# A change to a kernel

A Trainium2 kernel in raw Bass. Each change is traced through the code before it is run; then its result is given, and at the end why.

## The inputs

From the reference program:

~~~python
kernel_name = 'mk_seq_preln_d1_jaxref_r8_2951e1'
_drawn_inputs = setup_inputs
def setup_inputs(seed: int=0):
    np.random.seed(seed)
    _w = jnp.asarray
    def _L0_attn_setup():
        import jax, jax.numpy as jnp
        import numpy as np
        DIM = 128
        HEADS = 16
        DIM_HEAD = 64
        SCALE = 16.0
        EPS = 1e-05
        def layernorm(x, g):
            mean = jnp.mean(x, axis=-1, keepdims=True)
            var = jnp.var(x, axis=-1, keepdims=True)
            return (x - mean) * jax.lax.rsqrt(var + EPS) * g
        def l2norm(t):
            return t / jnp.maximum(jnp.linalg.norm(t, axis=-1, keepdims=True), 1e-12)
        key = jax.random.key(seed)
        ks = jax.random.split(key, 5)
        inner = HEADS * DIM_HEAD
        x = jax.random.normal(ks[0], (2, 256, DIM), dtype=jnp.float32)
        Wq = jax.random.normal(ks[1], (inner, DIM), dtype=jnp.float32) * 0.02
        Wkv = jax.random.normal(ks[2], (2 * DIM_HEAD, DIM), dtype=jnp.float32) * 0.02
        Wout = jax.random.normal(ks[3], (DIM, inner), dtype=jnp.float32) * 0.02
        g1 = jnp.ones((DIM,), dtype=jnp.float32)
        g2 = jnp.ones((DIM,), dtype=jnp.float32)
        return {'x': x, 'g1': g1, 'Wq': Wq, 'Wkv': Wkv, 'Wout': Wout, 'g2': g2}
    _L0_attn_in = _L0_attn_setup()
    def _L0_ffn_setup():
        import jax, jax.numpy as jnp
        import numpy as np
        import math
        N_EXP = 8
        TOP_K = 2
        CAPACITY_FACTOR = 1.25
        def _capacity(num_tokens):
            cap = math.floor(TOP_K * CAPACITY_FACTOR * num_tokens / N_EXP)
            cap += cap % 2
            return int(cap)
        key = jax.random.key(seed)
        k1, k2, k3, k4 = jax.random.split(key, 4)
        B, C, d = (4, 128, 128)
        x = jax.random.normal(k1, (B, C, d), dtype=jnp.float32)
        w_g = jax.random.normal(k2, (d, N_EXP), dtype=jnp.float32) * 0.02
        c_fc = jax.random.normal(k3, (N_EXP, d, 4 * d), dtype=jnp.float32) * 0.02
        c_proj = jax.random.normal(k4, (N_EXP, 4 * d, d), dtype=jnp.float32) * 0.02
        return {'x': x, 'w_g': w_g, 'c_fc': c_fc, 'c_proj': c_proj}
    _L0_ffn_in = _L0_ffn_setup()
    _d = {'L0_attn_x': _L0_attn_in['x'], 'L0_attn_g1': _L0_attn_in['g1'], 'L0_attn_Wq': _L0_attn_in['Wq'], 'L0_attn_Wkv': _L0_attn_in['Wkv'], 'L0_attn_Wout': _L0_attn_in['Wout'], 'L0_attn_g2': _L0_attn_in['g2'], 'L0_ffn_w_g': _L0_ffn_in['w_g'], 'L0_ffn_c_fc': _L0_ffn_in['c_fc'], 'L0_ffn_c_proj': _L0_ffn_in['c_proj']}
    _x0 = _d['L0_attn_x']
    _d['L0_attn_x'] = jax.random.normal(jax.random.fold_in(jax.random.key(seed), 1), (8, 512, 128), dtype=_x0.dtype)
    del _x0
    return _d
def setup_inputs(seed=0):
    import zlib
    import numpy as np
    out = dict(_drawn_inputs(seed))
    spreads = {'L0_attn_g1': (1.0, 0.2), 'L0_attn_g2': (1.0, 0.2)}
    factors = {}
    for name, (base, spread) in spreads.items():
        noise = np.random.default_rng([zlib.crc32(name.encode()), seed]).standard_normal(out[name].shape)
        drawn = base * np.exp(spread * noise) if base else spread * noise
        out[name] = jnp.asarray(drawn.astype(out[name].dtype))
    for name, factor in factors.items():
        out[name] = (out[name] * factor).astype(out[name].dtype)
    return out
~~~

## The kernel

This version passes the check below. Parts that the changes do not touch are left out, as marked.

~~~python
from contextlib import ExitStack
import numpy as np
import concourse.bass as bass
from concourse import mybir
ALU = mybir.AluOpType
ACT = mybir.ActivationFunctionType
F32 = mybir.dt.float32
BF16 = mybir.dt.bfloat16
F32R = mybir.dt.float32r
U32 = mybir.dt.uint32
I32 = mybir.dt.int32
AX_X = mybir.AxisListType.X
P = 128
TOPK = 2
EPS = 1e-5
SCALE = 16.0
CAPACITY_FACTOR = 1.25
A_JOBS = {
    0: [[], [], ["xnT"]],
    1: [["kv"], [], ["q0"]],
    2: [["q1"], ["q2"], ["q3"]],
    3: [["q4"], ["q5"], ["q6"]],
    4: [["q7"], ["qT0"], ["qT1"]],
    5: [["qT2"], ["qT3"], []],
    6: [[], ["qT4"], ["qT5"]],
    7: [["qT6"], ["kT"], ["qT7"]],
}
Q_SUMS = {2: [0, 1], 3: [2, 3], 4: [4, 5, 6], 5: [7]}
Q_SCALES = {3: (0, {1: [0], 2: [1]}), 4: (0, {0: [2], 1: [3]}), 5: (1, {1: [0], 2: [1]}), 6: (1, {0: [2], 1: [3]})}
ORDER = ["xnT", "y0", "y1", "kv", "q0", "q1", "q2", "q3", "q4", "q5", "q6", "x1T", "q7", "qT0", "qT1",
         "logits", "qT2", "qT3", "ranks", "qT4", "qT5", "qT6", "kT", "qT7"]
OF_LAST = ("y0", "y1", "x1T", "logits", "ranks")
FIRST_ORDER = ["xnT", "kv"] + [f"q{j}" for j in range(8)] + [f"qT{p}" for p in range(7)] + ["kT", "qT7"]
ROOT_STEPS = 8
def build(nc, x, g1, wqT, wkvT, woT, g2, w_g, c_fc, c_proj, out):
    B, N, D = x.shape
    NT = N // P
    T = B * N
    HD = wqT.shape[1]
    DH = wkvT.shape[1] // 2
    H = HD // DH
    PAIRS = H // 2
    E = w_g.shape[1]
    F = c_fc.shape[2]
    FC = F // P
    CAP = int(TOPK * CAPACITY_FACTOR * T / E)
    CAP += CAP % 2
    CT = CAP // P
    GT = 2
    GR = CT // GT
    ROW = D + 2
    FAR = 1.0e6
    TINY_Q = (1e-12 / SCALE) ** 2
    TINY_K = 1e-24
    PADS = 16
    assert D == P and DH == 64 and NT == 4 and PAIRS == 8 and CT % GT == 0 and E % 2 == 0
    x_t = x.rearrange("b (t p) d -> b p t d", p=P)
# ... lines 58 to 60 left out
    dispatch = nc.dram_tensor("dispatch", [E * CAP, ROW], F32, kind="Internal").ap()
    combine = nc.dram_tensor("combine", [TOPK * T, D], F32, kind="Internal").ap()
# ... lines 63 to 66 left out
    with ExitStack() as ctx:
        def sb(name, shape, dt=F32):
            return ctx.enter_context(nc.sbuf_tensor(name, shape, dt))
        def ps(name, shape, dt=F32):
            return ctx.enter_context(nc.psum_tensor(name, shape, dt))
        def sem(name):
            return ctx.enter_context(nc.semaphore(name))
# ... lines 74 to 82 left out
        before = sb("before", [P, P], BF16)
# ... lines 84 to 112 left out
        sums = sb("sums", [P, N])
        den_inv = sb("den_inv", [P, N])
        probs = sb("probs", [P, 2, 2, 1280])
        oT = sb("oT", [P, PAIRS, N])
# ... lines 117 to 126 left out
        x1T = sb("x1T", [P, N])
# ... lines 128 to 164 left out
        (scores_ready, exp_done, masked, pv_ready, pv_out, den_ready, o_normed) = [sem(n) for n in (
            "scores_ready", "exp_done", "masked", "pv_ready", "pv_out", "den_ready", "o_normed")]
# ... lines 167 to 189 left out
        def bank(job):
            return rotating[ORDER.index(job) % 2]
        def past(n):
            return max(n, 0) if isinstance(n, int) else n
        def batches(eng, run):
            run(0, False, True)
            with eng.Fori(1, B - 1) as b:
                run(b, True, True)
            run(B - 1, True, False)
        def score_blocks(s):
            return {0: [(0, 0, 512, 0)], 1: [(1, 128, 384, 0), (3, 384, 128, 384)], 2: [(2, 256, 256, 0)]}[s]
        def prob_block(jt, it):
            return {0: it * P, 1: 512 + (it - 1) * P, 2: 1024 + (it - 2) * P, 3: 896}[jt]
        W_ITERS = E // 2
        GROUPS = 2 * GR
        def expert_pairs(eng, run):
            run(0)
            with eng.Fori(1, W_ITERS - 1) as m:
                run(m)
            run(W_ITERS - 1)
# ... lines 210 to 212 left out
        def _(sp):
# ... lines 214 to 222 left out
            def next_x(b):
                sp.wait_ge(xn_ready, past(b))
                sp.dma_start(x_in[:], x_t[b]).then_inc(x_loaded, 16)
            next_x(1)
            with sp.Fori(2, B) as b:
                next_x(b)
                sp.wait_ge(x1_ready, past(b - 1))
                sp.dma_start(x_res[:], x_t[b - 1]).then_inc(xres_loaded, 16)
            sp.wait_ge(x1_ready, past(B - 1))
            sp.dma_start(x_res[:], x_t[B - 1]).then_inc(xres_loaded, 16)
            def expert_loads(m, first):
                for u in range(2):
                    e = m * 2 + u
                    if not first:
                        sp.wait_ge(y2_ps, past(GROUPS * (m - 1) + GR * (u + 1)))
                    sp.dma_start(fc_sb[u][:], fc_t[e]).then_inc(w_loaded[u], 16)
                    sp.dma_start(proj_sb[u][:], proj_t[e]).then_inc(w_loaded[u], 16)
                    if first and u == 0:
                        sp.wait_ge(dispatched, PADS + 128 * B)
                    if not first:
                        sp.wait_ge(y2_ready, past(GROUPS * (m - 1) + GR * (u + 1)))
                    sp.dma_start(xt[u][:], dispatch_e[e]).then_inc(xt_loaded[u], 16)
            expert_loads(0, True)
# ... lines 246 to 259 left out
        def _(pool):
            nc.gpsimd.dma_start(g1_col[:], g1.rearrange("(p o) -> p o", o=1)).then_inc(g_in, 16)
            nc.gpsimd.dma_start(g2_row[:], g2.rearrange("(o d) -> o d", o=1).broadcast_to([P, D])).then_inc(g_in, 16)
            nc.gpsimd.memset(ident[:], 0.0).then_inc(pool_const, 1)
            nc.gpsimd.memset(before[:], 1.0).then_inc(pool_const, 1)
            nc.gpsimd.memset(ones[:], 1.0).then_inc(pool_const, 1)
            nc.gpsimd.iota(e_down[:], pattern=[[0, NT], [-1, E]], base=E, channel_multiplier=0,
                           allow_small_or_imprecise_dtypes=True).then_inc(pool_const, 1)
            nc.gpsimd.iota(token_id[:], pattern=[[P, NT]], base=0, channel_multiplier=1,
                           allow_small_or_imprecise_dtypes=True).then_inc(pool_const, 1)
            nc.gpsimd.memset(minus_half[:], -0.5).then_inc(pool_const, 1)
            pool.wait_ge(pool_const, 6)
            nc.gpsimd.affine_select(out=ident[:], in_=ident[:], compare_op=ALU.not_equal, fill=1.0, base=0,
                                    pattern=[[-1, P]], channel_multiplier=1).then_inc(consts_ready, 1)
            nc.gpsimd.affine_select(out=before[:], in_=before[:], compare_op=ALU.is_gt, fill=0.0, base=0,
                                    pattern=[[1, P]], channel_multiplier=-1).then_inc(consts_ready, 1)
            def keys_norm(n):
                pool.wait_ge(k_guarded, n + 1)
                nc.gpsimd.tensor_tensor(k_rn[:], k_ss[:], minus_half[:], ALU.pow).then_inc(k_root, 1)
                pool.wait_ge(k_root, n + 1)
                for a in range(2):
                    last = nc.gpsimd.tensor_tensor(k_two[:, :, a, :], kv_sb[:, :, 0:DH],
                                                   k_rn[:].unsqueeze(2).broadcast_to([P, NT, DH]), ALU.mult)
                last.then_inc(k_normed, 1)
            def keep_x1(b):
                pool.wait_ge(rows_ready, b + 1)
                nc.gpsimd.tensor_copy(x1_all[:, bass.ds(b * NT, NT), :], yn[:])
                nc.gpsimd.tensor_copy(rows[:, :, 1, 0:D], rows[:, :, 0, 0:D]).then_inc(x1_kept, 1)
            def q_scale(n, half, its):
                pool.wait_ge(q_root, ROOT_STEPS * (2 * n + half + 1))
                for it in its:
                    q = q_tok[:, it, half * 512:half * 512 + 512].rearrange("p (h d) -> p h d", d=DH)
                    nc.gpsimd.tensor_tensor(q, q, q_unit[:, half, it, :].unsqueeze(2).broadcast_to([P, 8, DH]),
                                            ALU.mult).then_inc(q_normed, 1)
            def causal(b, p, s):
                pool.wait_ge(exp_done, 24 * b + 3 * p + s + 1)
                pool.sem_inc(waits_apart, 1)
                for jt, i0, n, c in score_blocks(s):
                    v = probs[:, p % 2, :, 512 * s + c:512 * s + c + P]
                    last = nc.gpsimd.affine_select(out=v, in_=v, compare_op=ALU.is_ge, fill=0.0, base=0,
                                                   pattern=[[0, 2], [1, P]], channel_multiplier=-1)
                last.then_inc(masked, 1)
            def divide(b, p):
                pool.wait_ge(den_ready, 16 * b + 2 * p + 2)
                if p == 0:
                    pool.wait_ge(y_ps, past(2 * b))
                nc.gpsimd.tensor_tensor(oT[:, p, :], sums[:], den_inv[:], ALU.mult).then_inc(o_normed, 1)
            def dispatch_rows(b, parts):
                for i in parts:
                    if i == 0:
                        pool.wait_ge(slots_ready, b + 1)
                        pool.wait_ge(x1_kept, b + 1)
                        pool.wait_ge(dispatched, PADS + 128 * b)
                        pool.sem_inc(waits_apart, 1)
                    k, it = 1 - i // NT, i % NT
                    pool.indirect_dma_start(
                        out=dispatch, out_offset=bass.IndirectOffsetOnAxis(ap=slot_u[:, it, k:k + 1], axis=0),
                        in_=rows[:, it, k, :], in_offset=None, bounds_check=E * CAP - 1,
                        oob_is_err=False).then_inc(dispatched, 16)
            pool.wait_ge(memset_ready, 4)
            pool.dma_start(dispatch_init, pad_rows[:].rearrange("p q r -> p (q r)").unsqueeze(1).broadcast_to(
                [P, dispatch_init.shape[1], 4 * ROW])).then_inc(dispatched, 16)
            keys_norm(0)
            for half in range(2):
                q_scale(0, half, range(NT))
            def run(b, has_rows, has_next):
                for p in range(PAIRS):
                    for s in range(3):
                        causal(b, p, s)
                        if s == 2 and (p > 0 or not (isinstance(b, int) and b == 0)):
                            divide(*((b, p - 1) if p > 0 else (b - 1, 7)))
                        if has_next and p == 2 and s == 2:
                            keys_norm(b + 1)
                        if has_next and p in Q_SCALES and s in Q_SCALES[p][1]:
                            q_scale(b + 1, Q_SCALES[p][0], Q_SCALES[p][1][s])
                        if p == 5 and s == 0 and not (isinstance(b, int) and b == 0):
                            keep_x1(b - 1)
                        if has_rows and 3 * p + s < TOPK * NT:
                            dispatch_rows(b - 2, [3 * p + s])
            run(0, False, True)
            run(1, False, True)
            with pool.Fori(2, B - 1) as b:
                run(b, True, True)
            run(B - 1, True, False)
            divide(B - 1, 7)
            dispatch_rows(B - 2, range(TOPK * NT))
            keep_x1(B - 1)
            dispatch_rows(B - 1, range(TOPK * NT))
            pool.wait_ge(init_done, 16)
            def groups(m):
                for u in range(2):
                    pool.wait_ge(dest_ready, 2 * m + u + 1)
                    pool.sem_inc(waits_apart, 1)
                    for r in range(GR):
                        k = GR * u + r
                        pool.wait_ge(y2_ready, GROUPS * m + k + 1)
                        pool.sem_inc(waits_apart, 1)
                        for i in range(GT):
                            t = GT * r + i
                            pool.indirect_dma_start(
                                out=combine, out_offset=bass.IndirectOffsetOnAxis(ap=dest_u[u][:, t:t + 1], axis=0),
                                in_=y_sb[:, k % 2, i, :], in_offset=None, bounds_check=TOPK * T - 1,
                                oob_is_err=False).then_inc(sent[k % 2], 16)
            expert_pairs(pool, groups)
            for i in range(2):
                pool.wait_ge(sent[i], 16 * GT * W_ITERS * GR)
        @block.scalar
        def _(act):
            def q_copy(n, j):
                half, it = divmod(j, NT)
                act.wait_ge(q_ps, 8 * n + j + 1)
                act.wait_ge(qT_ps, past(8 * n))
                act.wait_ge(q_summed, past(8 * n))
                src = bank(f"q{j}")
                nc.scalar.copy(q_tok[:, it, half * 512:half * 512 + 512], src[:])
                nc.scalar.activation(q_sq[:, j, :], src[:], ACT.Square).then_inc(q_squared, 1)
            def qT_copy(n, p):
                act.wait_ge(qT_ps, 8 * n + p + 1)
                src = bank(f"qT{p}")
                nc.scalar.copy(qT[0:DH, p, 0, :], src[0:DH, :])
                nc.scalar.copy(qT[DH:P, p, 1, :], src[DH:P, :]).then_inc(qT_hi_ready, 1)
            def kv_copy(n):
                act.wait_ge(kv_ps, n + 1)
                act.wait_ge(k_normed, past(n))
                act.wait_ge(v_ready, past(n))
                nc.scalar.copy(kv_sb[:].rearrange("p t d -> p (t d)"), bank("kv")[:]).then_inc(kv_out, 1)
            def kT_copy(n):
                act.wait_ge(kT_ps, n + 1)
                act.wait_ge(scores_ready, past(24 * n))
                nc.scalar.copy(kT_hi[:], bank("kT")[:]).then_inc(kT_hi_ready, 1)
            def y_copy(b, i):
                act.wait_ge(y_ps, 2 * b + i + 1)
                nc.scalar.copy(y_tok[:, 2 * i:2 * i + 2, :].rearrange("p t d -> p (t d)"),
                               bank(f"y{i}")[:, 0:2 * D]).then_inc(y_copied, 1)
            def values_out(b, p, head):
                h = 16 * b + 2 * p + head
                act.wait_ge(pv_ready, h + 1)
                act.wait_ge(o_normed, past(8 * b + p))
                own = slice(head * DH, head * DH + DH)
                nc.scalar.copy(sums[own, :], pv[head][own, :]).then_inc(pv_out, 1)
            def x1T_copy(b):
                act.wait_ge(x1T_ps, b + 1)
                nc.scalar.copy(x1T[:], bank("x1T")[:]).then_inc(x1T_ready, 1)
            def a_job(n, job):
                if job == "kv":
                    kv_copy(n)
                elif job == "kT":
                    kT_copy(n)
                elif job.startswith("qT"):
                    qT_copy(n, int(job[2:]))
                elif job.startswith("q"):
                    q_copy(n, int(job[1:]))
            def jobs(n, p, place):
                for job in A_JOBS[p][place] if p in A_JOBS else []:
                    a_job(n, job)
            def exp(b, p, s):
                act.wait_ge(scores_ready, 24 * b + 3 * p + s + 1)
                act.wait_ge(pv_ready, past(16 * b + 2 * (p - 1)))
                n = (512, 512, 256)[s]
                c = 512 * s
                slot = (p + s) % 2
                nc.scalar.activation(probs[:, p % 2, :, c:c + n], scores[slot][:, :, 0:n], ACT.Exp,
                                     scale=SCALE).then_inc(exp_done, 1)
            def gap_exponential(b):
                act.wait_ge(gap_ready, b + 1)
                nc.scalar.activation(gap_exp[:], gap[:], ACT.Exp).then_inc(gap_exp_ready, 1)
            for job in FIRST_ORDER:
                a_job(0, job)
            def run(b, has_prev, has_next):
                for p in range(PAIRS):
                    pb, pp = (b, p - 1) if p >= 1 else (b - 1, 7)
                    has_values = p >= 1 or has_prev
                    exp(b, p, 0)
                    if p == 1 and has_prev:
                        y_copy(b - 1, 0)
                    exp(b, p, 1)
                    if p == 1 and has_prev:
                        y_copy(b - 1, 1)
                    if has_values:
                        values_out(pb, pp, 0)
                    if p == 4 and has_prev:
                        x1T_copy(b - 1)
                    if has_next:
                        jobs(b + 1, p, 0)
                    exp(b, p, 2)
                    if has_next:
                        jobs(b + 1, p, 1)
                    if has_values:
                        values_out(pb, pp, 1)
                    if has_next:
                        jobs(b + 1, p, 2)
                    if p == 5 and has_prev:
                        gap_exponential(b - 1)
            batches(act, run)
            for head in range(2):
                values_out(B - 1, 7, head)
            for i in range(2):
                y_copy(B - 1, i)
            x1T_copy(B - 1)
            gap_exponential(B - 1)
            def groups(m):
                for k in range(GROUPS):
                    g = GROUPS * m + k
                    act.wait_ge(h_ready, g + 1)
                    act.wait_ge(y2_ps, past(g - 1))
                    nc.scalar.activation(hT[:, k % 2], h_ps[k % 2], ACT.Gelu).then_inc(gelu_done, 1)
            expert_pairs(act, groups)
        @block.tensor
        def _(pe):
            def scores_step(b, p, s):
                g = 24 * b + 3 * p + s
                pe.wait_ge(exp_done, past(g - 1))
                if s == 0:
                    pe.wait_ge(qT_ready, 8 * b + p + 1)
                    if p == 0:
                        pe.wait_ge(kT_ready, b + 1)
                slot = scores[(p + s) % 2]
                for jt, i0, n, c in score_blocks(s):
                    for k_part in (kT_hi, kT_lo):
                        for head in range(2):
                            last = nc.tensor.matmul(slot[:, head, c:c + n], k_part[:, jt * P:jt * P + P],
                                                    qT[:, p, head, i0:i0 + n], start=(k_part is kT_hi),
                                                    stop=(k_part is kT_lo))
                last.then_inc(scores_ready, 1)
            def values(b, p, head):
                pe.wait_ge(den_ready, past(16 * b + 2 * p + head - 1))
                pe.wait_ge(masked, 24 * b + 3 * p + 3)
                if p == 0:
                    pe.wait_ge(v_ready, b + 1)
                sides = slice(DH, 3 * DH) if head == 0 else slice(0, 2 * DH)
                for jt in range(NT):
                    c = prob_block(jt, jt)
                    n = N - jt * P
                    last = nc.tensor.matmul(pv[head][:, jt * P:N], v_ones[:, jt, sides],
                                            probs[:, p % 2, head, c:c + n], start=(jt == 0), stop=(jt == NT - 1))
                last.then_inc(pv_ready, 1)
            def evacuated(job, n):
                for name, done, per_batch in (
                        ("qT", qT_ready, 8), ("q", q_squared, 8), ("y", y_copied, 2), ("x1T", x1T_ready, 1),
                        ("xnT", xnT_ready, 1), ("kv", kv_out, 1), ("kT", kT_ready, 1), ("logits", lg_ready, 1),
                        ("ranks", rank_out, 1)):
                    if job.startswith(name):
                        i = int(job[len(name):]) if per_batch > 1 else 0
                        first = 1 if name == "ranks" else 0
                        return done, per_batch * n + i + 1 + first
            def bank_user(job, b, has_prev, has_next):
                at = ORDER.index(job)
                for other in reversed(ORDER[at % 2:at:2]):
                    if has_prev if other in OF_LAST else has_next:
                        return evacuated(other, b - 1 if other in OF_LAST else b + 1)
                return evacuated(ORDER[-2 + at % 2], b)
            def first_bank_user(job):
                before = [o for o in FIRST_ORDER[:FIRST_ORDER.index(job)] if bank(o) is bank(job)]
                return evacuated(before[-1], 0) if before else None
            def transposes_in(tile_of, dst):
                for it in range(NT):
                    last = nc.tensor.transpose(dst[:, it * P:it * P + P], tile_of(it), ident[:])
                return last
            def a_job(n, job, free):
                dst = bank(job)
                if free is not None:
                    pe.wait_ge(*free)
                if job == "xnT":
                    pe.wait_ge(xn_ready, n + 1)
# ... lines 524 to 535 left out
                elif job.startswith("qT"):
                    p = int(job[2:])
                    pe.wait_ge(q_normed, 8 * n + (4 if p < 4 else 8))
                    transposes_in(lambda it: q_tok[:, it, p * P:p * P + P], dst).then_inc(qT_ps, 1)
                else:
# ... lines 541 to 544 left out
                    nc.tensor.matmul(dst[:], xnT_lo[:, tile], wq_hi[:, heads],
                                     start=False, stop=True).then_inc(q_ps, 1)
            def out_projection(b, i, free):
                pe.wait_ge(o_normed, 8 * b + 8)
                pe.wait_ge(*free)
                for t in range(2):
                    it = 2 * i + t
                    for c in range(PAIRS):
                        last = nc.tensor.matmul(bank(f"y{i}")[:, t * D:t * D + D], oT[:, c, it * P:it * P + P],
                                                wo_sb[:, c, :], start=(c == 0), stop=(c == PAIRS - 1))
                last.then_inc(y_ps, 1)
            def x1_transposes(b, free):
                pe.wait_ge(rows_ready, b + 1)
                pe.wait_ge(*free)
                transposes_in(lambda it: rows[:, it, 0, 0:D], bank("x1T")).then_inc(x1T_ps, 1)
            def router(b, free):
                pe.wait_ge(x1T_ready, b + 1)
                pe.wait_ge(*free)
                for it in range(NT):
                    last = nc.tensor.matmul(bank("logits")[:, it * E:it * E + E], x1T[:, it * P:it * P + P],
                                            wg_sb[:], start=True, stop=True)
                last.then_inc(lg_ps, 1)
            def ranks(b, free):
                pe.wait_ge(mask_ready, b + 1)
                pe.wait_ge(*free)
                W2 = TOPK * E
                m = mask[:].rearrange("p t k e -> p t (k e)")
                for it in range(NT + 1):
                    for jt in range(min(it + 1, NT)):
                        last = nc.tensor.matmul(bank("ranks")[:, it * W2:it * W2 + W2],
                                                before[:] if jt == it else ones[:], m[:, jt, :],
                                                start=(jt == 0), stop=(jt == min(it, NT - 1)))
                last.then_inc(rank_ps, 1)
            pe.wait_ge(consts_ready, 2)
            for job in FIRST_ORDER:
                if job == "kv":
                    pe.wait_ge(w_split, 2)
                a_job(0, job, first_bank_user(job))
            pe.wait_ge(wo_in, 16)
            pe.wait_ge(wg_in, 16)
            def run(b, has_prev, has_next):
                for p in range(PAIRS):
                    pb, pp = (b, p - 1) if p >= 1 else (b - 1, 7)
                    has_values = p >= 1 or has_prev
                    def jobs(place):
                        if has_next and p in A_JOBS:
                            for job in A_JOBS[p][place]:
                                a_job(b + 1, job, bank_user(job, b, has_prev, has_next))
                    def free(job):
                        return bank_user(job, b, has_prev, has_next)
                    scores_step(b, p, 0)
                    if p == 1 and has_prev:
                        out_projection(b - 1, 0, free("y0"))
                    scores_step(b, p, 1)
                    if p == 1 and has_prev:
                        out_projection(b - 1, 1, free("y1"))
                    if has_values:
                        values(pb, pp, 0)
                    if p == 4 and has_prev:
                        x1_transposes(b - 1, free("x1T"))
                    if p == 5 and has_prev:
                        router(b - 1, free("logits"))
                    if p == 6 and has_prev:
                        ranks(b - 1, free("ranks"))
                    jobs(0)
                    scores_step(b, p, 2)
                    jobs(1)
                    if has_values:
                        values(pb, pp, 1)
                    jobs(2)
            batches(pe, run)
            b = B - 1
            values(b, 7, 0)
            values(b, 7, 1)
            out_projection(b, 0, evacuated("ranks", b - 1))
            out_projection(b, 1, evacuated("ranks", b - 1))
            x1_transposes(b, evacuated("y1", b))
            router(b, evacuated("y1", b))
            ranks(b, evacuated("logits", b))
            banks = rotating
            def transposes(m, k):
                u, r = divmod(k, GR)
                if r == 0:
                    pe.wait_ge(xt_loaded[u], 16 * (m + 1))
                pe.wait_ge(xtT_ready, past(GROUPS * m + k - 1))
                for i in range(GT):
                    last = nc.tensor.transpose(banks[k % 2][:, i * P:i * P + P], xt[u][:, GT * r + i, 0:D], ident[:])
                last.then_inc(xtT_ps, 1)
            def up(m, k):
                u, r = divmod(k, GR)
                g = GROUPS * m + k
                if r == 0:
                    pe.wait_ge(w_loaded[u], 32 * (m + 1))
                pe.wait_ge(xtT_ready, g + 1)
                pe.wait_ge(gelu_done, past(g - 1))
                for c in range(FC):
                    last = nc.tensor.matmul(h_ps[k % 2][:, c, :], fc_sb[u][:, c * P:c * P + P], xtT[:, k % 2, :],
                                            start=True, stop=True)
                last.then_inc(h_ready, 1)
            def down(m, k):
                u = k // GR
                g = GROUPS * m + k
                pe.wait_ge(gelu_done, g + 1)
                pe.wait_ge(y2_ready, past(g - 1))
                for i in range(GT):
                    for c in range(FC):
                        last = nc.tensor.matmul(pv[k % 2][:, i * P:i * P + P], hT[:, k % 2, c, i * P:i * P + P],
                                                proj_sb[u][:, c, :], start=(c == 0), stop=(c == FC - 1))
                last.then_inc(y2_ps, 1)
            pe.wait_ge(rank_out, B + 1)
            transposes(0, 0)
            def groups(m):
                first = isinstance(m, int) and m == 0
                final = isinstance(m, int) and m == W_ITERS - 1
                for k in range(GROUPS):
# ... lines 660 to 672 left out
        def _(dve):
            v = nc.vector
            def inverse_root(x, y, t, step, at):
                v.tensor_scalar(y.bitcast(I32), x.bitcast(I32), -0.5, 1597463007.0, ALU.mult, ALU.add).then_inc(step, 1)
                dve.wait_ge(step, at + 1)
                v.tensor_tensor(t, x, y, ALU.mult).then_inc(step, 1)
                dve.wait_ge(step, at + 2)
                v.tensor_tensor(t, t, y, ALU.mult).then_inc(step, 1)
                dve.wait_ge(step, at + 3)
                v.scalar_tensor_tensor(out=t, in0=t, scalar=-10.0 / 3.0, in1=t, op0=ALU.add, op1=ALU.mult).then_inc(step, 1)
                dve.wait_ge(step, at + 4)
                v.scalar_tensor_tensor(out=y, in0=t, scalar=5.0, in1=y, op0=ALU.add, op1=ALU.mult).then_inc(step, 1)
                dve.wait_ge(step, at + 5)
                v.tensor_tensor(t, x, y, ALU.mult).then_inc(step, 1)
                dve.wait_ge(step, at + 6)
                v.scalar_tensor_tensor(out=t, in0=t, scalar=-27.0 / 1024.0, in1=y, op0=ALU.mult,
                                       op1=ALU.mult).then_inc(step, 1)
                dve.wait_ge(step, at + 7)
                v.scalar_tensor_tensor(out=y, in0=t, scalar=0.5625, in1=y, op0=ALU.add, op1=ALU.mult).then_inc(step, 1)
                dve.wait_ge(step, at + ROOT_STEPS)
            MOMENT_STEPS = 3 + ROOT_STEPS
            def moments(src, stats, mv, var, rstd, tmp, step, at, gain=1.0, guard=EPS):
# ... lines 695 to 702 left out
                dve.wait_ge(step, at + 2)
                v.tensor_scalar(var[:], mv[:, :, 1], gain, guard, ALU.mult, ALU.add).then_inc(step, 1)
                dve.wait_ge(step, at + 3)
                inverse_root(var[:], rstd[:], tmp[:], step, at + 3)
            def normalise(src, dst, mv, rstd, done):
                for it in range(NT):
                    last = v.tensor_scalar(dst(it), src[:, it, :], mv[:, it, 0:1], rstd[:, it:it + 1],
                                           ALU.subtract, ALU.mult)
                last.then_inc(done, 1)
            def input_norms(n):
                dve.wait_ge(x_loaded, 16 * (n + 1))
                dve.wait_ge(xnT_ps, past(n))
                moments(x_in, ln_stats, ln_mv, ln_var, ln_rstd, ln_tmp, ln_step, MOMENT_STEPS * n, 1.0 + EPS, EPS * EPS)
                normalise(x_in, lambda it: xn[:, it, :], ln_mv, ln_rstd, xn_ready)
            def a_job(n, job):
                if job == "xnT":
                    dve.wait_ge(xnT_ps, n + 1)
                    dve.wait_ge(q_ps, past(8 * n))
                    v.tensor_scalar(xnT_hi[:], bank(job)[:], g1_col[:, 0:1], None, ALU.mult).then_inc(xnT_hi_ready, 1)
                    dve.wait_ge(xnT_hi_ready, n + 1)
                    v.scalar_tensor_tensor(out=xnT_lo[:], in0=bank(job)[:], scalar=g1_col[:, 0:1],
# ... lines 724 to 728 left out
                elif job.startswith("qT"):
                    p = int(job[2:])
                    dve.wait_ge(qT_hi_ready, 8 * n + p + 1)
                    v.tensor_tensor(qT[DH:P, p, 0, :], bank(job)[0:DH, :], qT[0:DH, p, 0, :].bitcast(F32), ALU.subtract)
                    v.tensor_tensor(qT[0:DH, p, 1, :], bank(job)[DH:P, :], qT[DH:P, p, 1, :].bitcast(F32),
                                    ALU.subtract).then_inc(qT_ready, 1)
            def key_sums(n):
                dve.wait_ge(kv_out, n + 1)
                v.tensor_tensor(k_sq[:], kv_sb[:, :, 0:DH], kv_sb[:, :, 0:DH], ALU.mult).then_inc(k_step, 1)
                dve.wait_ge(k_step, 2 * n + 1)
                v.tensor_reduce(k_ss[:], k_sq[:], AX_X, ALU.add).then_inc(k_step, 1)
                dve.wait_ge(k_step, 2 * n + 2)
                v.tensor_scalar(k_ss[:], k_ss[:], TINY_K, None, ALU.max).then_inc(k_guarded, 1)
            def q_sums(n, js):
                for j in js:
                    half, it = divmod(j, NT)
                    dve.wait_ge(q_squared, 8 * n + j + 1)
                    v.tensor_reduce(q_ss[:, half, it, :], q_sq[:, j, :].rearrange("p (h d) -> p h d", d=DH),
                                    AX_X, ALU.add).then_inc(q_summed, 1)
                    if it == NT - 1:
                        dve.wait_ge(q_summed, 8 * n + j + 1)
                        v.tensor_scalar(q_ss[:, half], q_ss[:, half], TINY_Q, None, ALU.max).then_inc(q_guarded, 1)
                        dve.wait_ge(q_guarded, 2 * n + half + 1)
                        dve.wait_ge(q_normed, past(8 * n + NT * (half - 1)))
                        flat = [a.rearrange("p t h -> p (t h)") for a in (q_ss[:, half], q_unit[:, half], q_tmp[:])]
                        inverse_root(*flat, q_root, ROOT_STEPS * (2 * n + half))
            def values_in(b):
                dve.wait_ge(pv_ready, past(16 * b))
                v.tensor_copy(v_ones[:, :, DH:2 * DH], kv_sb[:, :, DH:2 * DH]).then_inc(v_ready, 1)
            def o_norm(b, p, head):
                h = 16 * b + 2 * p + head
                dve.wait_ge(pv_out, h + 1)
                dve.wait_ge(o_normed, past(8 * b + p))
                own, other = slice(head * DH, head * DH + DH), slice(DH - head * DH, 2 * DH - head * DH)
                v.reciprocal(den_inv[own, :], pv[head][other, :]).then_inc(den_ready, 1)
            C_STEPS = 2 * MOMENT_STEPS
            def y_moments(b):
                dve.wait_ge(y_copied, 2 * b + 2)
                moments(y_tok, c_stats, c_mv, c_var, c_rstd, c_tmp, c_step, C_STEPS * b)
            def x1_from_y(b):
                dve.wait_ge(xres_loaded, 16 * (b + 1))
                dve.wait_ge(x1_kept, past(b))
                normalise(y_tok, lambda it: yn[:, it, :], c_mv, c_rstd, y_normed)
                dve.wait_ge(y_normed, b + 1)
                v.tensor_tensor(yn[:], yn[:], g2_row[:].unsqueeze(1).broadcast_to([P, NT, D]),
                                ALU.mult).then_inc(y_scaled, 1)
                dve.wait_ge(y_scaled, b + 1)
                v.tensor_tensor(yn[:], yn[:], x_res[:], ALU.add).then_inc(x1_ready, 1)
            def x1_moments(b):
                dve.wait_ge(x1_ready, b + 1)
                moments(yn, c_stats, c_mv, c_var, c_rstd, c_tmp, c_step, C_STEPS * b + MOMENT_STEPS)
            def x1_norms(b):
                dve.wait_ge(dispatched, PADS + 128 * b)
                normalise(yn, lambda it: rows[:, it, 0, 0:D], c_mv, c_rstd, rows_ready)
            def logits_out(b):
                dve.wait_ge(lg_ps, b + 1)
                v.tensor_copy(logits[:].rearrange("p t e -> p (t e)"), bank("logits")[:, 0:NT * E]).then_inc(lg_ready, 1)
            def choose(b):
                at = 12 * b
                dve.wait_ge(lg_ready, b + 1)
                for k in range(TOPK):
                    src = logits if k == 0 else lg_rest
                    v.tensor_reduce(top[:, k, :], src[:], AX_X, ALU.max).then_inc(r_step, 1)
                    dve.wait_ge(r_step, at + 6 * k + 1)
                    v.tensor_tensor(eq[:], src[:], top[:, k, :].unsqueeze(2).broadcast_to([P, NT, E]),
                                    ALU.is_equal).then_inc(r_step, 1)
                    dve.wait_ge(r_step, at + 6 * k + 2)
                    v.tensor_tensor(eq[:], eq[:], e_down[:], ALU.mult).then_inc(r_step, 1)
                    dve.wait_ge(r_step, at + 6 * k + 3)
                    v.tensor_reduce(pick[:, k, :], eq[:], AX_X, ALU.max).then_inc(r_step, 1)
# ... lines 799 to 801 left out
                    if k == 0:
                        last.then_inc(r_step, 1)
                        dve.wait_ge(r_step, at + 5)
                        v.scalar_tensor_tensor(out=lg_rest[:], in0=mask[:, :, 0, :], scalar=-3.0e38,
                                               in1=logits[:], op0=ALU.mult, op1=ALU.add).then_inc(r_step, 1)
                        dve.wait_ge(r_step, at + 6)
                last.then_inc(mask_ready, 1)
# ... lines 809 to 816 left out
            def ranks_out(b):
                dve.wait_ge(rank_ps, b + 1)
                at = 8 * b
                W2 = TOPK * E
                v.tensor_tensor(rank[:].rearrange("p t k e -> p t (k e)"),
                                bank("ranks")[:, 0:(NT + 1) * W2].rearrange("p (t w) -> p t w", t=NT + 1)[:, 0:NT, :],
                                count[:].rearrange("p k e -> p (k e)").unsqueeze(1).broadcast_to([P, NT, W2]), ALU.add)
                v.tensor_scalar(rows[:, :, 0, D + 1], token_id[:], 0.0, None, ALU.add)
                v.tensor_scalar(rows[:, :, 1, D + 1], token_id[:], float(T), None, ALU.add).then_inc(rank_step, 1)
                dve.wait_ge(rank_step, at + 1)
                v.tensor_tensor(count[:].rearrange("p k e -> p (k e)"), count[:].rearrange("p k e -> p (k e)"),
                                bank("ranks")[:, NT * W2:NT * W2 + W2], ALU.add).then_inc(rank_out, 1)
            def slots(b):
                at = 8 * b
                v.tensor_scalar(token_id[:], token_id[:], float(N), None, ALU.add)
                v.tensor_tensor(rank[:].rearrange("p t k e -> p t (k e)"), rank[:].rearrange("p t k e -> p t (k e)"),
                                mask[:].rearrange("p t k e -> p t (k e)"), ALU.mult).then_inc(rank_step, 1)
                dve.wait_ge(rank_step, at + 2)
                dve.wait_ge(rank_out, b + 2)
                v.tensor_tensor(first_sel[:], mask[:, :, 1, :],
                                count[:, 0, :].unsqueeze(1).broadcast_to([P, NT, E]), ALU.mult).then_inc(rank_step, 1)
                dve.wait_ge(rank_step, at + 3)
                v.tensor_reduce(rank_sel[:].rearrange("p t k -> p (t k)"), rank[:].rearrange("p t k e -> p (t k) e"),
# ... lines 840 to 848 left out
                v.scalar_tensor_tensor(out=slot_f[:, :, 1], in0=pick[:, 1, :], scalar=-float(CAP),
                                       in1=rank_sel[:, :, 1], op0=ALU.mult, op1=ALU.subtract).then_inc(rank_step, 1)
                dve.wait_ge(rank_step, at + 6)
                v.tensor_scalar(slot_f[:, :, 0], slot_f[:, :, 0], float(E * CAP), None, ALU.add)
# ... lines 853 to 880 left out
            for job in FIRST_ORDER[10:]:
                a_job(0, job)
            def run(b, has_prev, has_next):
                for p in range(PAIRS):
                    pb, pp = (b, p - 1) if p >= 1 else (b - 1, 7)
                    has_values = p >= 1 or has_prev
                    def jobs(place):
                        if has_next and p in A_JOBS:
                            for job in A_JOBS[p][place]:
                                a_job(b + 1, job)
                    if p == 0 and has_next:
                        input_norms(b + 1)
                    if p == 4 and has_prev:
                        x1_norms(b - 1)
                    if has_values:
                        o_norm(pb, pp, 0)
                    if p == 5 and has_prev:
                        logits_out(b - 1)
                    if p == 6 and has_prev:
                        ranks_out(b - 1)
                    jobs(0)
                    if p == 1 and has_next:
                        key_sums(b + 1)
                    if p == 2 and has_prev:
                        y_moments(b - 1)
                    if has_next:
                        q_sums(b + 1, Q_SUMS.get(p, []))
                    jobs(1)
                    if has_values:
                        o_norm(pb, pp, 1)
                    if p == 0:
                        values_in(b)
                    if p == 2 and has_prev:
                        x1_from_y(b - 1)
                    if p == 3 and has_prev:
                        x1_moments(b - 1)
                    if p == 5 and has_prev:
                        choose(b - 1)
                    jobs(2)
                    if p == 6 and has_prev:
                        slots(b - 1)
# ... lines 922 to 934 left out
            def xtT_copy(m, k):
                g = GROUPS * m + k
                u, r = divmod(k, GR)
                if r == 0:
                    dve.wait_ge(xt_loaded[u], 16 * (m + 1))
                    if not (isinstance(m, int) and m == 0):
                        for i in range(2):
                            dve.wait_ge(sent[i], past(16 * GT * (GR * (m - 1) + (GR * (u + 1) + 1 - i) // 2)))
                    v.tensor_copy(dest_u[u][:], xt[u][:, :, D + 1]).then_inc(dest_ready, 1)
                dve.wait_ge(xtT_ps, g + 1)
                dve.wait_ge(h_ready, past(g - 1))
                v.tensor_copy(xtT[:, k % 2, :], banks[k % 2][:, 0:GT * P]).then_inc(xtT_ready, 1)
            def weigh(m, k):
                g = GROUPS * m + k
                u, r = divmod(k, GR)
                dve.wait_ge(y2_ps, g + 1)
                dve.wait_ge(sent[k % 2], 16 * GT * (GR * m + k // 2))
                for i in range(GT):
                    t = GT * r + i
                    last = v.tensor_scalar(y_sb[:, k % 2, i, :], pv[k % 2][:, i * P:i * P + P],
                                           xt[u][:, t, D:D + 1], None, ALU.mult)
                last.then_inc(y2_ready, 1)
# ... lines 957 to 980 left out
def kernel(L0_attn_x, L0_attn_g1, L0_attn_Wq, L0_attn_Wkv, L0_attn_Wout, L0_attn_g2, L0_ffn_w_g, L0_ffn_c_fc,
# ... lines 982 to 996 left out
    args = [nc.dram_tensor(n, a.shape, mybir.dt.from_np(a.dtype), kind="ExternalInput").ap() for n, a in arrays.items()]
    out = nc.dram_tensor("out", arrays["x"].shape, F32, kind="ExternalOutput").ap()
# ... lines 999 to 1002 left out
~~~

## The check

Each version is built for the chip and then run in the instruction-level simulator with its race detector on. The run must end, and the outputs must be finite and agree with the reference within bounds. A version can fail by a data race, a semaphore race, a deadlock, NaN or inf, wrong values, a read of memory that it has not written, or a refusal by the build. The simulator fills memory that was never written with NaN and refuses most reads of bytes that still belong to an earlier tile.

## Change 1, to the kernel above

~~~diff
--- before.py
+++ after.py
@@ -27,7 +27,7 @@
 }
 Q_SUMS = {2: [0, 1], 3: [2, 3], 4: [4, 5, 6], 5: [7]}
 Q_SCALES = {3: (0, {1: [0], 2: [1]}), 4: (0, {0: [2], 1: [3]}), 5: (1, {1: [0], 2: [1]}), 6: (1, {0: [2], 1: [3]})}
-ORDER = ["xnT", "y0", "y1", "kv", "q0", "q1", "q2", "q3", "q4", "q5", "q6", "x1T", "q7", "qT0", "qT1",
+ORDER = ["xnT", "y0", "kv", "y1", "q0", "q1", "q2", "q3", "q4", "q5", "q6", "x1T", "q7", "qT0", "qT1",
          "logits", "qT2", "qT3", "ranks", "qT4", "qT5", "qT6", "kT", "qT7"]
 OF_LAST = ("y0", "y1", "x1T", "logits", "ranks")
 FIRST_ORDER = ["xnT", "kv"] + [f"q{j}" for j in range(8)] + [f"qT{p}" for p in range(7)] + ["kT", "qT7"]
@@ -299,11 +299,6 @@
                     last = nc.gpsimd.affine_select(out=v, in_=v, compare_op=ALU.is_ge, fill=0.0, base=0,
                                                    pattern=[[0, 2], [1, P]], channel_multiplier=-1)
                 last.then_inc(masked, 1)
-            def divide(b, p):
-                pool.wait_ge(den_ready, 16 * b + 2 * p + 2)
-                if p == 0:
-                    pool.wait_ge(y_ps, past(2 * b))
-                nc.gpsimd.tensor_tensor(oT[:, p, :], sums[:], den_inv[:], ALU.mult).then_inc(o_normed, 1)
             def dispatch_rows(b, parts):
                 for i in parts:
                     if i == 0:
@@ -326,8 +321,6 @@
                 for p in range(PAIRS):
                     for s in range(3):
                         causal(b, p, s)
-                        if s == 2 and (p > 0 or not (isinstance(b, int) and b == 0)):
-                            divide(*((b, p - 1) if p > 0 else (b - 1, 7)))
                         if has_next and p == 2 and s == 2:
                             keys_norm(b + 1)
                         if has_next and p in Q_SCALES and s in Q_SCALES[p][1]:
@@ -341,7 +334,6 @@
             with pool.Fori(2, B - 1) as b:
                 run(b, True, True)
             run(B - 1, True, False)
-            divide(B - 1, 7)
             dispatch_rows(B - 2, range(TOPK * NT))
             keep_x1(B - 1)
             dispatch_rows(B - 1, range(TOPK * NT))
@@ -430,18 +422,18 @@
                     pb, pp = (b, p - 1) if p >= 1 else (b - 1, 7)
                     has_values = p >= 1 or has_prev
                     exp(b, p, 0)
+                    exp(b, p, 1)
+                    if has_values:
+                        values_out(pb, pp, 0)
                     if p == 1 and has_prev:
                         y_copy(b - 1, 0)
-                    exp(b, p, 1)
-                    if p == 1 and has_prev:
-                        y_copy(b - 1, 1)
-                    if has_values:
-                        values_out(pb, pp, 0)
                     if p == 4 and has_prev:
                         x1T_copy(b - 1)
                     if has_next:
                         jobs(b + 1, p, 0)
                     exp(b, p, 2)
+                    if p == 1 and has_prev:
+                        y_copy(b - 1, 1)
                     if has_next:
                         jobs(b + 1, p, 1)
                     if has_values:
@@ -593,13 +585,11 @@
                     def free(job):
                         return bank_user(job, b, has_prev, has_next)
                     scores_step(b, p, 0)
+                    scores_step(b, p, 1)
+                    if has_values:
+                        values(pb, pp, 0)
                     if p == 1 and has_prev:
                         out_projection(b - 1, 0, free("y0"))
-                    scores_step(b, p, 1)
-                    if p == 1 and has_prev:
-                        out_projection(b - 1, 1, free("y1"))
-                    if has_values:
-                        values(pb, pp, 0)
                     if p == 4 and has_prev:
                         x1_transposes(b - 1, free("x1T"))
                     if p == 5 and has_prev:
@@ -608,6 +598,8 @@
                         ranks(b - 1, free("ranks"))
                     jobs(0)
                     scores_step(b, p, 2)
+                    if p == 1 and has_prev:
+                        out_projection(b - 1, 1, free("y1"))
                     jobs(1)
                     if has_values:
                         values(pb, pp, 1)
@@ -761,6 +753,11 @@
                 dve.wait_ge(o_normed, past(8 * b + p))
                 own, other = slice(head * DH, head * DH + DH), slice(DH - head * DH, 2 * DH - head * DH)
                 v.reciprocal(den_inv[own, :], pv[head][other, :]).then_inc(den_ready, 1)
+                if head == 1:
+                    if p == 0:
+                        dve.wait_ge(y_ps, past(2 * b))
+                    dve.wait_ge(den_ready, h + 1)
+                    v.tensor_tensor(oT[:, p, :], sums[:], den_inv[:], ALU.mult).then_inc(o_normed, 1)
             C_STEPS = 2 * MOMENT_STEPS
             def y_moments(b):
                 dve.wait_ge(y_copied, 2 * b + 2)
~~~

### Trace

1. The diff in order.
 - `ORDER`: swaps `kv` and `y1`; touches the two `rotating` PSUM banks through `bank(job)` and the waits built by `bank_user`/`first_bank_user`.
 - Pool: `divide` is deleted, with its waits on `den_ready` and `y_ps`, its write of `oT` and its inc of `o_normed`; three call sites go (the definition, the loop call, the tail call).
 - ACT `run`: `y_copy(b-1, 0)` moves after `values_out(pb, pp, 0)`, and `y_copy(b-1, 1)` after `exp(b, p, 2)`.
 - PE `run`: `out_projection(…, 0)` moves after `values(…, 0)`, and `out_projection(…, 1)` after `scores_step(b, p, 2)`.
 - DVE `o_norm`: at head 1 the multiply into `oT` is added, with waits on `y_ps` (p = 0) and `den_ready`, and inc of `o_normed`.

2. Banks under the new list. The indices are xnT 0, y0 1, kv 2, y1 3, q0 4, q1 5, …, x1T 11, q7 12, logits 15, ranks 18, kT 22, qT7 23. `rotating[ORDER.index(job) % 2]` gives xnT 0, y0 1, kv 0, y1 1, x1T 1, logits 1, ranks 0. Before the change y0 was on 1, y1 on 0 and kv on 1. So y0 and y1 now share a bank, and both use columns 0 to 255: `bank(f"y{i}")[:, t * D:t * D + D]` for t = 0, 1.

3. First batch. `first_bank_user("kv")` now finds xnT on bank 0 and returns `xnT_ready` >= 1. q0 (bank 0) finds kv, so `kv_out` >= 1. q1 is the first user of bank 1 and gets None, with nothing earlier in that bank in `FIRST_ORDER`. This closes.

4. Middle batch, b = 3, p = 1, on PE: scores 0, scores 1, values head 0, y0, kv, scores 2, y1, values head 1, q0. Does each bank user wait for its predecessor? y0: `ORDER[1:1:2]` is empty, so `evacuated("qT7", 3)`, `qT_ready` >= 32. kv: xnT of batch 4, `xnT_ready` >= 5. y1: `ORDER[1:3:2]` is [y0], so `y_copied` >= 2·2+0+1 = 5, the increment of `y_copy(2, 0)`. q0 waits for kv, q1 for y1 (`y_copied` >= 6). The issue order matches `ORDER`, so the loop is covered.

5. Could the new loop order deadlock? In p = 1 ACT runs exp 0, exp 1, values head 0, `y_copy(b-1, 0)`, `kv_copy`, exp 2, `y_copy(b-1, 1)`. PE needs the first copy before y1, and that copy waits only on `y_ps` >= 2(b-1)+1, which y0 gives. `values_out(b, 0, 0)` waits on `pv_ready`, which PE posts before y0, and on `o_normed` >= 8b, which DVE posts in p = 0. DVE then waits at `o_norm(b, 0, 1)` for `y_ps` >= 2b, given by y1 of b-1; PE issues y1 before values head 1 and needs nothing from that DVE step. No cycle.

6. The moved multiply. Who writes its inputs? At head 1, `dve.wait_ge(pv_out, h + 1)` with h = 16b+2p+1 covers both ACT copies into `sums`. `dve.wait_ge(den_ready, h + 1)` covers both reciprocals, so the same-engine read after write, which the Trainium skill's VectorE page says needs a semaphore, is guarded. Next writers: `values_out` waits `o_normed` >= 8b+p, and the next reciprocals do too. At b = 0, p = 0 the `o_normed` wait is 0; at the last pair o_normed reaches 8B. The count per pair is still one. Both inputs are full SBUF tiles starting at partition 0, so the two-quadrant hazard does not arise.

7. Does `oT` get overwritten while PE reads it? The p = 0 write waits `y_ps` >= 2b, both projections of b-1; p > 0 follows in DVE order after that wait. Closed.

8. Waits that left Pool. `causal` still waits `exp_done`; `keys_norm` waits `k_guarded`, which follows `kv_out` of the new batch, itself after PE's old kT transposes; `q_scale` waits `q_root`. `probs` reuse is held by ACT's `pv_ready` wait. None leaned on `den_ready`.

9. The last batch inside `run`, has_next False: y1 waits y0's copy of B-2, x1T waits `evacuated("y1", …)`, ranks on bank 0 now has no earlier last-batch user and takes `evacuated("kT", b)`. Fine.

10. The tail on PE, untouched by the diff:
 `out_projection(b, 0, evacuated("ranks", b - 1))`
 `out_projection(b, 1, evacuated("ranks", b - 1))`
 With B = 8, b = 7: both wait `o_normed` >= 64 and `rank_out` >= 6+0+1+1 = 8. Does the second wait for the copy of y0? y0 completes and raises `y_ps` to 15; ACT's `y_copy(7, 0)` waits for exactly 15 and then reads `bank("y0")[:, 0:256]`, bank 1. PE's y1 has both of its waits already met and goes straight on with `start=(c == 0)` writes to `bank("y1")`, also bank 1, same columns. `y_copied` >= 15 is waited on nowhere between them. Under the old list y1 was on bank 0 and no such wait was needed.

11. Could something else order them? PE's other waits come after y1 (`x1_transposes` waits `rows_ready` and `y_copied`). What DVE raises for PE here, `o_normed` and `rank_out`, is already met before y0. ACT's copy depends on `y_ps`, not the reverse. So the ScalarE read and the TensorE write of one bank and the same bytes are unordered. The Trainium skill's PSUM page calls two engines on one bank and quadrant at once a `PSUM_COLLISION`; here the bytes coincide too. In effect y0's values may be replaced by y1's before they are copied, so the numbers could also be wrong for the last batch.

12. Weighing. The loop, the moved multiply and the Pool removal all close. The tail is unordered on every schedule, since no semaphore connects read and write, so a race detector should report it at batch 7's output projections before any comparison of values. Wrong values would be a later symptom. No deadlock or build refusal is visible. The forecast is a data race in bank 1 between `y_copy(B - 1, 0)` and `out_projection(b, 1, …)`.

Verdict before the run: it fails with a data race (chance of passing: 3 in 100).

### Result

The version failed with a data race.

~~~text
PsumBankConflict: PSUM bank conflict (core 0): Activation READ(rotating1) and the earlier PE WRITE(rotating1) both use PSUM bank 7, partitions 0-31, and nothing orders them: the earlier instruction is PE instruction #2539 and engine Activation is only synchronized with PE instructions through #2538.
Prior Instruction I-3329 :  PE Matmult wait:S[rank_out]>=8 out=[dt.float32@rotating1_set:[[512, 128], [1, 128]]] in=[dt.float32@wo_sb_set:[[1024, 128], [1, 128]], dt.float32@oT_set+256:[[4096, 128], [1, 128]]] start_tensor_calc=True stop_tensor_calc=False tile_size=(128, 128) tile_position=(0, 0) 
Current Instruction I-1809 : ACT TensorCopy wait:S[y_ps]>=15 out=[dt.float32@y_tok_set:[[512, 128], [1, 256]]] in=[dt.float32@rotating1_set:[[512, 128], [1, 256]]]  update:S[y_copied]++1
~~~

## Trying a fix

Step 10 found it: `y_copy(7, 0)`, the Activation read waiting `y_ps` >= 15, meets PE #2539, y1's write waiting `rank_out` >= 8, in rotating1. While y0 and y1 share that bank, a repair must order y1 after that copy. Only the tail's second projection lacks this wait; `evacuated("y0", b)` supplies `y_copied` >= 15.

~~~diff
--- before.py
+++ after.py
@@ -610,5 +610,5 @@
             values(b, 7, 1)
             out_projection(b, 0, evacuated("ranks", b - 1))
-            out_projection(b, 1, evacuated("ranks", b - 1))
+            out_projection(b, 1, evacuated("y0", b))
             x1_transposes(b, evacuated("y1", b))
             router(b, evacuated("y1", b))
~~~

PE now issues y1 only after the copy of y0, which needs just `y_ps` >= 15 from y0, so no cycle arises. The dropped `rank_out` >= 8 is already met before y0 on the same queue. The sixteenth `y_copied` increment follows y1, so the count is safe. The remaining risk is a hidden fault in left-out lines, such as the DVE tail; a pass is likely. Chance of passing: 90 in 100.

The patched version passed the check.

The pass confirms that y1 of batch 7 now follows the copy of y0 and the check found no second fault, the left-out DVE tail included; the patched version was not run on a chip. It cures the fault and adds no more order than the shared bank needs. In the tail, y1's matmuls can no longer overlap y0's copy-out; the rest of the change stays. A separate `pe.wait_ge` before that line would serve too.

## Why change 1 failed

The rule comes from the message and from the Trainium skill's PSUM page: two engines on one bank and quadrant need ordering. The loop derives its waits from `ORDER`; the tail's are written by hand, and separate banks protected them before the change. A chip could be harmed: the page describes `PSUM_COLLISION` and wrong read data, and y1 overwrites the same columns 0 to 255 (not run).

The trace in hindsight. Steps 10 and 11 decided it, and both hold.

Step 1 has one false count: "three call sites go (the definition, the loop call, the tail call)". Two calls go, plus the definition. Nothing later rests on it.

The indices, the loop waits of 32, 5, 5 and 6, and the tail's 64 recount correctly. The doubts closed in steps 3 to 9 (first batch, loop cycle, multiply moved to DVE, reuse of `oT`) fit the simulator pass of the patched version, which differs only in the tail wait. The wrong values mentioned in step 11 were not seen in a run, since the race ended it first.

To carry over. When a change moves jobs to other PSUM banks, check the hand-written waits outside the generated loop: each next writer of a bank must be ordered, directly or through other waits, after the copy-out of that bank's new previous user.
